# Regrouping the recurrent matmuls into one PSUM bank per half and gate, with two shared banks for the input projections, and new load and activation ordering

A Trainium2 kernel in raw Bass, reviewed for correctness before it was run.

## The reference

~~~python
import numpy as np
import jax
import jax.numpy as jnp
def _softmax(x, axis=-1):
    return jax.nn.softmax(x, axis=axis)
def _gelu(x):
    return jax.nn.gelu(x, approximate=True)
def _silu(x):
    return jax.nn.silu(x)
def _sigmoid(x):
    return jax.nn.sigmoid(x)
def _layernorm(x, axis=-1, eps=1e-05):
    m = jnp.mean(x, axis=axis, keepdims=True)
    v = jnp.var(x, axis=axis, keepdims=True)
    return (x - m) / jnp.sqrt(v + eps)
def _scatter_add(tgt, idx, src, axis=0):
    return tgt.at[idx].add(src)
def _segment_sum(src, seg, n):
    return jax.ops.segment_sum(src, seg, n)
kernel_name = 'mk_cond_resid_d1_seqx_r2_0a40cd'
def setup_inputs(seed: int=0):
    np.random.seed(seed)
    _w = jnp.asarray
    def _rec_inputs():
        import jax
        import jax.numpy as jnp
        _rk = jax.random.key(seed)
        x = -0.000125 + 0.9999 * jax.random.normal(jax.random.fold_in(_rk, 1), (8, 512, 512), jnp.float32)
        _lenS = 512 - jax.random.randint(jax.random.fold_in(_rk, 7), (8,), 0, max(1, 512 // 4) + 1, jnp.int32)
        _lenS2 = 512 - jax.random.randint(jax.random.fold_in(_rk, 8), (8,), 0, max(1, 512 // 4) + 1, jnp.int32)
        cond_1024 = -0.00493535 + 1.00056 * jax.random.normal(jax.random.fold_in(_rk, 11), (8, 512), jnp.float32)
        return (x, cond_1024)
    x, cond_1024 = _rec_inputs()
    def _L0_cond_setup():
        import jax, jax.numpy as jnp
        import numpy as np
        INPUT_DIM = 512
        LATENT_DIM = 512
        key = jax.random.key(seed)
        ks = jax.random.split(key, 8)
        B, T = (64, 256)
        concat_dim = INPUT_DIM + LATENT_DIM
        s = lambda fan_in: 1.0 / np.sqrt(fan_in)
        return {'x': jax.random.normal(ks[0], (B, T, INPUT_DIM), dtype=jnp.float32), 'h0': jax.random.normal(ks[1], (B, LATENT_DIM), dtype=jnp.float32), 'w_W': jax.random.uniform(ks[2], (concat_dim, 2 * LATENT_DIM), jnp.float32, -s(concat_dim), s(concat_dim)), 'w_b': jax.random.uniform(ks[3], (2 * LATENT_DIM,), jnp.float32, -s(concat_dim), s(concat_dim)), 'wx_W': jax.random.uniform(ks[4], (INPUT_DIM, LATENT_DIM), jnp.float32, -s(INPUT_DIM), s(INPUT_DIM)), 'wx_b': jax.random.uniform(ks[5], (LATENT_DIM,), jnp.float32, -s(INPUT_DIM), s(INPUT_DIM)), 'wh_W': jax.random.uniform(ks[6], (LATENT_DIM, LATENT_DIM), jnp.float32, -s(LATENT_DIM), s(LATENT_DIM)), 'wh_b': jax.random.uniform(ks[7], (LATENT_DIM,), jnp.float32, -s(LATENT_DIM), s(LATENT_DIM))}
    _L0_cond_all = _L0_cond_setup()
    _L0_cond_in = {k: v for k, v in _L0_cond_all.items() if k in ('w_W', 'w_b', 'wx_W', 'wx_b', 'wh_W', 'wh_b')}
    del _L0_cond_all
    return {'x': x, 'cond_1024': cond_1024, 'L0_cond_w_W': _L0_cond_in['w_W'], 'L0_cond_w_b': _L0_cond_in['w_b'], 'L0_cond_wx_W': _L0_cond_in['wx_W'], 'L0_cond_wx_b': _L0_cond_in['wx_b'], 'L0_cond_wh_W': _L0_cond_in['wh_W'], 'L0_cond_wh_b': _L0_cond_in['wh_b']}
def reference(x, cond_1024, L0_cond_w_W, L0_cond_w_b, L0_cond_wx_W, L0_cond_wx_b, L0_cond_wh_W, L0_cond_wh_b):
    import jax
    import jax.numpy as jnp
    def _L0_cond_ref(x, h0, w_W, w_b, wx_W, wx_b, wh_W, wh_b):
        import jax, jax.numpy as jnp
        import numpy as np
        INPUT_DIM = 512
        LATENT_DIM = 512
        xT = jnp.swapaxes(x, 0, 1)
        def step(h, x_t):
            fused = jax.nn.sigmoid(jnp.concatenate([x_t, h], axis=-1) @ w_W + w_b)
            hidden_state, output_state = jnp.split(fused, 2, axis=-1)
            memory_state = x_t @ wx_W + wx_b + hidden_state * (h @ wh_W + wh_b)
            h_new = output_state * h + (1.0 - output_state) * jnp.tanh(memory_state)
            return (h_new, h_new)
        _, hs = jax.lax.scan(step, h0, xT)
        return jnp.swapaxes(hs, 0, 1)
    x = x + _L0_cond_ref(x, cond_1024, L0_cond_w_W, L0_cond_w_b, L0_cond_wx_W, L0_cond_wx_b, L0_cond_wh_W, L0_cond_wh_b)
    return x
_drawn_inputs = setup_inputs
def setup_inputs(seed=0):
    import zlib
    import numpy as np
    out = dict(_drawn_inputs(seed))
    spreads = {}
    factors = {'L0_cond_w_b': 25.789, 'L0_cond_wx_b': 2.765, 'L0_cond_wh_b': 5.617}
    for name, (base, spread) in spreads.items():
        noise = np.random.default_rng([zlib.crc32(name.encode()), seed]).standard_normal(out[name].shape)
        drawn = base * np.exp(spread * noise) if base else spread * noise
        out[name] = jnp.asarray(drawn.astype(out[name].dtype))
    for name, factor in factors.items():
        out[name] = (out[name] * factor).astype(out[name].dtype)
    return out
~~~

## The kernel before

This version passed the check below.

~~~python
import concourse.bass as bass
from concourse import mybir
from contextlib import ExitStack
F32 = mybir.dt.float32
ALU = mybir.AluOpType
ACT = mybir.ActivationFunctionType
P = 128
Q = 32
def build(nc, x, h0, w_h, w_x, b_x, b_h, out):
    KC, T, B = x.shape[1], x.shape[2], x.shape[3]
    GATES = 3
    R, M, Z = range(GATES)
    HALVES = 2
    HC = KC // HALVES
    HB = HC * B
    STEPS = 16
    RING = 4
    BLOCKS = T // STEPS
    TOK = STEPS * B
    UNITS = HALVES * GATES * HC
    S = STEPS - 1
    TILES = P // Q
    COLS = GATES * P
    x_list = [(u, k) for u in range(UNITS) for k in range(KC)]
    X_EACH = len(x_list) // STEPS
    X_UNITS = RING * X_EACH // KC
    X_ENDS = [[u for u, k in x_list[X_EACH * s:X_EACH * (s + 1)] if k == KC - 1] for s in range(STEPS)]
    RM_A = (0, P, 0)
    RM_B = (P, P, 1)
    Z_A = (2 * P, P // 2, 2)
    Z_B = (2 * P + P // 2, P // 2, 3)
    GROUP_BANKS = 4
    WX_PARTS = 6
    PAIR = 2
    TRI = 3
    REGION = HB * TRI
    HALF = REGION + 2
    ctx = ExitStack()
    with ctx:
        def sb(name, shape, dt=F32):
            return ctx.enter_context(nc.sbuf_tensor(name, shape, dt))
        def sem(name):
            return ctx.enter_context(nc.semaphore(name))
        def halves(name):
            return [sem(f"{name}{o}") for o in range(HALVES)]
        x_sb = sb("x_sb", [P, KC, T * B])
        x_next = sb("x_next", [P, RING, KC, TOK])
        wx_step = sb("wx_step", [P, RING, X_EACH, P])
        wx = sb("wx", [P, UNITS, KC, P])
        wh = sb("wh", [P, KC, TILES, COLS])
        bias_x = sb("bias_x", [P, UNITS])
        bias_h = sb("bias_h", [P, KC])
        xg = sb("xg", [P, 2, STEPS, UNITS, B])
        h_0 = sb("h_0", [P, KC, B])
        h = sb("h", [P, RING, HALVES, HALF])
        y = sb("y", [P, 2, KC, STEPS, B])
        turned = sb("turned", [P, HALVES, GATES, HC, Q])
        add = sb("add", [P, 2, HALVES, GATES, HB, PAIR])
        pre_r = sb("pre_r", [P, HALVES, HB])
        pre_z = sb("pre_z", [P, HALVES, HB])
        m_by = sb("m_by", [P, HALVES, HB, PAIR])
        m_pre = sb("m_pre", [P, HALVES, HB, PAIR])
        h_by = sb("h_by", [P, HALVES, HB, TRI])
        warm = sb("warm", [P, KC])
        ps = ctx.enter_context(nc.psum_tensor("ps", [P, 8, 512], F32))
        X_BANK = 4
        def h_of(s, k):
            o, ci = divmod(k, HC)
            at = 1 + TRI * B * ci + 1
            return h[:, s % RING, o, at:at + TRI * (B - 1) + 1:TRI]
        def product_of(o, g):
            return turned[:, o, g, :, 0:B]
        def x_of(par, o, g):
            return add[:, par, o, g, :, 1].rearrange("p (c b) -> p c b", b=B)
        bias_loaded = sem("bias_loaded")
        h0_loaded = sem("h0_loaded")
        wh_loaded = sem("wh_loaded")
        wx_loaded = [sem(f"wx_loaded{i}") for i in range(WX_PARTS)]
        x0_loaded = sem("x0_loaded")
        x_loaded = sem("x_loaded")
        x_next_loaded = [sem(f"x_next_loaded{r}") for r in range(RING)]
        wx_step_loaded = [sem(f"wx_step_loaded{r}") for r in range(RING)]
        y_stored = sem("y_stored")
        start_h = sem("start_h")
        ps_cleared = sem("ps_cleared")
        constants = sem("constants")
        rm_a_done = sem("rm_a_done")
        z_a_done = sem("z_a_done")
        rm_b_done = sem("rm_b_done")
        z_b_done = sem("z_b_done")
        rm_a_turned = sem("rm_a_turned")
        z_a_turned = sem("z_a_turned")
        rm_b_turned = sem("rm_b_turned")
        z_b_turned = sem("z_b_turned")
        x_product = sem("x_product")
        x_used = [sem(f"x_used{r}") for r in range(RING - 1)]
        r_summed = halves("r_summed")
        z_summed = halves("z_summed")
        r_ready = halves("r_ready")
        z_ready = halves("z_ready")
        m_pre_ready = halves("m_pre_ready")
        tanh_ready = halves("tanh_ready")
        h_ready = halves("h_ready")
        x_placed = sem("x_placed")
        hm_ready = halves("hm_ready")
        xg_ready = sem("xg_ready")
        xg_turned = sem("xg_turned")
        y_added = sem("y_added")
        y_taken = sem("y_taken")
        block = ctx.enter_context(nc.Block())
        def held(eng, value):
            return value if isinstance(value, int) else eng.snap(value)
        @block.sync
        def _(sp):
            sp.sem_inc(y_stored, 2 * 16)
            x_flat = x.rearrange("p c t b -> p c (t b)")
            out_flat = out.rearrange("p c t b -> p c (t b)")
            wx_flat = w_x.rearrange("p u k n -> p (u k) n")
            sp.dma_start(x_sb[:, :, 0:TOK], x_flat[:, :, 0:TOK]).then_inc(x0_loaded, 16)
            for i in range(WX_PARTS):
                us = slice(i * UNITS // WX_PARTS, (i + 1) * UNITS // WX_PARTS)
                sp.dma_start(wx[:, us], w_x[:, us]).then_inc(wx_loaded[i], 16)
                if i == 0:
                    sp.dma_start(bias_x[:, :], b_x).then_inc(bias_loaded, 16)
                    sp.dma_start(bias_h[:, :], b_h).then_inc(bias_loaded, 16)
                    sp.dma_start(h_0[:, :, :], h0).then_inc(h0_loaded, 16)
            for k in range(KC):
                sp.dma_start(wh[:, k], w_h[:, k]).then_inc(wh_loaded, 16)
            def load_wx(s):
                sp.dma_start(wx_step[:, s % RING], wx_flat[:, s * X_EACH:(s + 1) * X_EACH])\
                    .then_inc(wx_step_loaded[s % RING], 16)
            for r in range(RING):
                load_wx(r)
                sp.dma_start(x_next[:, r], x_flat[:, :, TOK:2 * TOK]).then_inc(x_next_loaded[r], 16)
            sp.dma_start(x_sb[:, :, TOK:2 * TOK], x_flat[:, :, TOK:2 * TOK]).then_inc(x_loaded, 16)
            with sp.Fori(0, BLOCKS) as i:
                after = sp.snap((i + 2) % BLOCKS)
                cols = bass.ds(sp.snap(after * TOK), TOK)
                sp.wait_ge(x_loaded, sp.snap(i * 16 + 16))
                sp.dma_start(x_sb[:, :, cols], x_flat[:, :, cols]).then_inc(x_loaded, 16)
                for s in range(STEPS):
                    if s % RING == 0:
                        turn = sp.snap(i * (STEPS // RING) + (s // RING + 1))
                    if s % RING < RING - 1:
                        sp.wait_ge(x_used[s % RING], turn)
                    else:
                        sp.wait_ge(x_product, sp.snap(i * UNITS + (s // RING + 1) * X_UNITS + UNITS))
                    load_wx((s + RING) % STEPS)
                    if s >= STEPS - RING:
                        sp.dma_start(x_next[:, s % RING], x_flat[:, :, cols]).then_inc(x_next_loaded[s % RING], 16)
                sp.wait_ge(y_added, sp.snap(i * STEPS + 2 * STEPS))
                sp.sem_inc(y_taken, 1)
                sp.dma_start(out_flat[:, :, bass.ds(sp.snap(i * TOK), TOK)],
                             y[:, bass.ds(sp.snap(i % 2), 1)].rearrange("p a c t b -> p (a c) (t b)"))\
                    .then_inc(y_stored, 16)
            sp.wait_ge(x_loaded, (BLOCKS + 1) * 16)
            for r in range(RING):
                sp.wait_ge(wx_step_loaded[r], (T // RING + 1) * 16)
                sp.wait_ge(x_next_loaded[r], (BLOCKS + 1) * 16)
            sp.wait_ge(y_stored, 16 * (BLOCKS + 2))
        @block.tensor
        def _(pe):
            def x_product_of(u, k, w, moving):
                for j in range(TILES):
                    at = slice(Q * j, Q * (j + 1))
                    mm = pe.matmul(ps[at, X_BANK + u % X_UNITS, 0:TOK], w[:, at], moving,
                                   start=(k == 0), stop=(k == KC - 1), tile_position=(0, Q * j))
                if k == KC - 1:
                    mm.then_inc(x_product, 1)
                return mm
            def first_x_products():
                for u, k in x_list:
                    if k == 0 and u >= X_UNITS:
                        pe.wait_ge(xg_ready, u - X_UNITS + 1)
                    if k == 0 and u * WX_PARTS % UNITS == 0:
                        pe.wait_ge(wx_loaded[u * WX_PARTS // UNITS], 16)
                    x_product_of(u, k, wx[:, u, k, :], x_sb[:, k, 0:TOK])
            def x_products(i, s):
                pe.wait_ge(wx_step_loaded[s], held(pe, i * 16 + 16))
                pe.wait_ge(x_next_loaded[s], held(pe, (i // (STEPS // RING)) * 16 + 16))
                for n in range(X_EACH):
                    u, k = divmod(s * X_EACH + n, KC)
                    if k == 0:
                        pe.wait_ge(xg_ready, held(pe, i * X_UNITS + (UNITS - X_UNITS + u + 1)))
                    last = x_product_of(u, k, wx_step[:, s, n, :], x_next[:, s, k, :])
                if s < RING - 1:
                    last.then_inc(x_used[s], 1)
            def products(group, half, s):
                at, cols, bank = group
                for k in range(half * HC, (half + 1) * HC):
                    for j in range(TILES):
                        mm = pe.matmul(ps[Q * j:Q * j + B, bank, 0:cols], h_of(s - 1, k),
                                       wh[:, k, j, at:at + cols], start=(k == 0), stop=(k == KC - 1),
                                       tile_position=(0, Q * j))
                return mm
            def step(t0, s):
                nxt = held(pe, t0 + (s + 1))
                pe.wait_ge(h_ready[0], nxt)
                products(RM_A, 0, s)
                products(RM_B, 0, s)
                pe.wait_ge(h_ready[1], nxt)
                products(RM_A, 1, s).then_inc(rm_a_done, 1)
                products(Z_A, 0, s)
                products(Z_A, 1, s).then_inc(z_a_done, 1)
                products(RM_B, 1, s).then_inc(rm_b_done, 1)
                pe.wait_ge(z_b_turned, nxt)
                products(Z_B, 0, s)
                products(Z_B, 1, s).then_inc(z_b_done, 1)
            pe.wait_ge(x0_loaded, 16)
            first_x_products()
            pe.wait_ge(wh_loaded, KC * 16)
            pe.wait_ge(ps_cleared, 1)
            with nc.Fori(0, T // RING, engines=(mybir.EngineType.PE,), hint_back_edge=True) as i:
                t0 = pe.snap(i * RING)
                for s in range(RING):
                    step(t0, s)
                    x_products(i, s)
        @block.scalar
        def _(act):
            def empty(u, which, unit0):
                act.wait_ge(bias_loaded, 2 * 16)
                act.wait_ge(x_product, unit0 + (u + 1))
                dst = xg[:, which, :, u, :].rearrange("p a t b -> p (a t) b")
                act.activation(dst, ps[:, X_BANK + u % X_UNITS, 0:TOK].rearrange("p (t b) -> p t b", b=B),
                               ACT.Identity, bias=bias_x[:, u:u + 1]).then_inc(xg_ready, 1)
            def place_x(which, s):
                dst = add[:, s % 2].rearrange("p o g i w -> p (o g i) w")[:, :, 1]
                act.activation(dst, xg[:, which, s].rearrange("p a u b -> p (a u b)"), ACT.Copy).then_inc(x_placed, 1)
            def reset(o, nxt):
                act.wait_ge(r_summed[o], nxt)
                act.activation(m_by[:, o, :, 1], pre_r[:, o, :], ACT.Sigmoid).then_inc(r_ready[o], 1)
            def update(o, nxt):
                act.wait_ge(z_summed[o], nxt)
                act.activation(h_by[:, o, :, 2], pre_z[:, o, :], ACT.Sigmoid).then_inc(z_ready[o], 1)
            def new(o, s, nxt):
                act.wait_ge(m_pre_ready[o], nxt)
                n_twice = h[:, (s - 1) % RING, o, 1:1 + REGION].rearrange("p (i w) -> p i w", w=TRI)[:, :, 0::2]
                act.activation(n_twice, m_pre[:, o, :, 1].unsqueeze(2).to_broadcast([P, HB, 2]), ACT.Tanh)\
                    .then_inc(tanh_ready[o], 1)
            def step(t0, s, this, other, unit0):
                nxt = held(act, t0 + (s + 1))
                reset(0, nxt)
                update(0, nxt)
                new(0, s, nxt)
                reset(1, nxt)
                update(1, nxt)
                new(1, s, nxt)
                for u in X_ENDS[s]:
                    empty(u, other, unit0)
                if s < S:
                    place_x(this, s + 1)
                else:
                    act.wait_ge(xg_ready, unit0 + UNITS)
                    act.sem_inc(xg_turned, 1)
                    place_x(other, 0)
            act.wait_ge(bias_loaded, 2 * 16)
            act.activation(warm[:, :], bias_h[:, :], ACT.Sigmoid)
            for u in range(UNITS):
                empty(u, slice(0, 1), 0)
            act.wait_ge(xg_ready, UNITS)
            place_x(slice(0, 1), 0)
            with nc.Fori(0, BLOCKS, engines=(mybir.EngineType.Activation,), hint_back_edge=True) as i:
                t0 = act.snap(i * STEPS)
                this = bass.ds(act.snap(i % 2), 1)
                other = bass.ds(act.snap((i + 1) % 2), 1)
                unit0 = act.snap(i * UNITS + UNITS)
                for s in range(STEPS):
                    step(t0, s, this, other, unit0)
        @block.vector
        def _(dve):
            def turn(bank, o, g0, g1):
                cols = (g1 - g0) * HC * Q
                return dve.transpose(turned[:, o, g0:g1].rearrange("p g c q -> p (g c) q"),
                                     ps[:, bank, 0:cols].rearrange("p (c q) -> p c q", q=Q))
            def sum_r(o, par, nxt):
                dve.tensor_tensor(pre_r[:, o].rearrange("p (c b) -> p c b", b=B), product_of(o, R), x_of(par, o, R),
                                  ALU.add).then_inc(r_summed[o], 1)
            def sum_z(o, par, nxt):
                dve.tensor_tensor(pre_z[:, o].rearrange("p (c b) -> p c b", b=B), product_of(o, Z), x_of(par, o, Z),
                                  ALU.add).then_inc(z_summed[o], 1)
            def mix_m(o, par, nxt):
                dve.wait_ge(r_ready[o], nxt)
                dve.wait_ge(hm_ready[o], nxt)
                dve.tensor_tensor_scan(m_pre[:, o].rearrange("p i w -> p (i w)"),
                                       m_by[:, o].rearrange("p i w -> p (i w)"),
                                       add[:, par, o, M].rearrange("p i w -> p (i w)"), 0.0, ALU.mult, ALU.add)\
                    .then_inc(m_pre_ready[o], 1)
            def mix_h(o, s, nxt):
                dve.wait_ge(tanh_ready[o], nxt)
                dve.wait_ge(z_ready[o], nxt)
                dve.tensor_tensor_scan(h[:, s % RING, o, 0:REGION], h_by[:, o].rearrange("p i w -> p (i w)"),
                                       h[:, (s - 1) % RING, o, 1:1 + REGION], 0.0, ALU.mult, ALU.add)\
                    .then_inc(h_ready[o], 1)
            def step(t0, i, s):
                nxt = held(dve, t0 + (s + 1))
                par = s % 2
                if s % RING == 0:
                    dve.wait_ge(y_added, held(dve, t0 + (s + STEPS)))
                dve.wait_ge(rm_a_done, nxt)
                turn(0, 0, R, Z).then_inc(rm_a_turned, 1)
                dve.wait_ge(rm_a_turned, nxt)
                dve.wait_ge(x_placed, nxt)
                sum_r(0, par, nxt)
                dve.wait_ge(z_a_done, nxt)
                turn(2, 0, Z, GATES).then_inc(z_a_turned, 1)
                dve.wait_ge(z_a_turned, nxt)
                sum_z(0, par, nxt)
                mix_m(0, par, nxt)
                dve.wait_ge(rm_b_done, nxt)
                turn(1, 1, R, Z).then_inc(rm_b_turned, 1)
                dve.wait_ge(rm_b_turned, nxt)
                sum_r(1, par, nxt)
                mix_h(0, s, nxt)
                dve.wait_ge(z_b_done, nxt)
                turn(3, 1, Z, GATES).then_inc(z_b_turned, 1)
                dve.wait_ge(z_b_turned, held(dve, t0 + (s + 2)))
                sum_z(1, par, nxt)
                mix_m(1, par, nxt)
                mix_h(1, s, nxt)
            dve.sem_inc(z_b_turned, 1)
            dve.memset(ps[:, 0:GROUP_BANKS, :], 0.0).then_inc(ps_cleared, 1)
            dve.memset(m_by[:, :, :, :], 0.0).then_inc(constants, 1)
            dve.memset(h_by[:, :, :, :], 0.0).then_inc(constants, 1)
            dve.memset(h[:, :, :, :], 0.0).then_inc(start_h, 1)
            dve.wait_ge(constants, 2)
            dve.memset(h_by[:, :, :, 1], -1.0).then_inc(constants, 1)
            dve.wait_ge(constants, 3)
            dve.wait_ge(ps_cleared, 1)
            dve.wait_ge(h0_loaded, 16)
            dve.wait_ge(start_h, 1)
            for o in range(HALVES):
                for ci in range(HC):
                    start = dve.tensor_copy(h_of(S, HC * o + ci), h_0[:, HC * o + ci, :])
                    start.then_inc(h_ready[o] if ci == HC - 1 else start_h, 1)
            dve.wait_ge(start_h, 1 + HALVES)
            with nc.Fori(0, BLOCKS, engines=(mybir.EngineType.DVE,), hint_back_edge=True) as i:
                t0 = dve.snap(i * STEPS)
                for s in range(STEPS):
                    step(t0, i, s)
        @block.gpsimd
        def _(pool):
            def hidden(o, par, nxt):
                pool.wait_ge(rm_b_turned if o else rm_a_turned, nxt)
                pool.tensor_tensor(add[:, par, o, M, :, 0].rearrange("p (c b) -> p c b", b=B), product_of(o, M),
                                   bias_h[:, HC * o:HC * (o + 1)].unsqueeze(2).to_broadcast([P, HC, B]), ALU.add)\
                    .then_inc(hm_ready[o], 1)
            def add_x(s, t0, which, after):
                if s == 0:
                    pool.wait_ge(y_stored, held(pool, t0 + 16))
                pool.wait_ge(h_ready[0], after)
                pool.wait_ge(h_ready[1], after)
                at = s * B
                cols = slice(t0 * B + at, t0 * B + at + B) if isinstance(t0, int) else bass.ds(t0 * B + at, B)
                hs = h[:, s % RING, :, 1:1 + REGION].rearrange("p o (c b w) -> p o c b w", b=B, w=TRI)[:, :, :, :, 1]
                pool.tensor_tensor(y[:, which, :, s, :].rearrange("p a (o c) b -> p (a o) c b", c=HC),
                                   x_sb[:, :, cols].rearrange("p (o c) b -> p o c b", c=HC), hs, ALU.add)\
                    .then_inc(y_added, 1)
            def step(t0, s, which):
                nxt = held(pool, t0 + (s + 1))
                for o in range(HALVES):
                    hidden(o, s % 2, nxt)
                add_x(s, t0, which, held(pool, t0 + (s + 2)))
            pool.sem_inc(y_added, STEPS)
            pool.wait_ge(bias_loaded, 2 * 16)
            pool.wait_ge(x0_loaded, 16)
            with nc.Fori(0, BLOCKS, engines=(mybir.EngineType.Pool,), hint_back_edge=True) as i:
                t0 = pool.snap(i * STEPS)
                which = bass.ds(pool.snap(i % 2), 1)
                pool.wait_ge(x_loaded, pool.snap(i * 16 + 16))
                for s in range(STEPS):
                    step(t0, s, which)
def kernel(x, cond_1024, L0_cond_w_W, L0_cond_w_b, L0_cond_wx_W, L0_cond_wx_b, L0_cond_wh_W, L0_cond_wh_b):
    import numpy as np
    import concourse.bacc as bacc
    from concourse.bass_utils import run_bass_kernel_spmd
    x, cond = np.asarray(x), np.asarray(cond_1024)
    w_W, wx_W, wh_W = np.asarray(L0_cond_w_W), np.asarray(L0_cond_wx_W), np.asarray(L0_cond_wh_W)
    w_b, wx_b, wh_b = np.asarray(L0_cond_w_b), np.asarray(L0_cond_wx_b), np.asarray(L0_cond_wh_b)
    B, T, D = x.shape
    KC = D // P
    J = P // Q
    def by_partition(a, axis):
        a = np.moveaxis(a, axis, 0)
        a = a.reshape(J, KC, Q, *a.shape[1:]).swapaxes(1, 2)
        return a.reshape(P, KC, *a.shape[3:])
    def gates(rz, m):
        return [rz[..., 0:D], m, rz[..., D:2 * D]]
    rows_h = by_partition(np.stack(gates(w_W[D:], wh_W), 1), 0)
    rows_x = by_partition(np.stack(gates(w_W[:D], wx_W), 1), 0)
    to_h = rows_h.reshape(P, KC, 3, J, 2, KC // 2, Q).transpose(0, 1, 3, 2, 4, 5, 6)
    h_cols = np.concatenate([to_h[:, :, :, g, o].reshape(P, KC, J, -1)
                             for g, o in ((slice(0, 2), 0), (slice(0, 2), 1), (2, 0), (2, 1))], 3)
    arrays = {
        "x": np.ascontiguousarray(by_partition(x, 2).transpose(0, 1, 3, 2)),
        "h0": np.ascontiguousarray(by_partition(cond, 1)),
        "w_h": np.ascontiguousarray(h_cols),
        "w_x": np.ascontiguousarray(rows_x.reshape(P, KC, 3, J, 2, KC // 2, Q).transpose(0, 4, 2, 5, 1, 3, 6)
                                    .reshape(P, 3 * KC, KC, P)),
        "b_x": np.ascontiguousarray(by_partition(np.stack(gates(w_b, wx_b), 1), 0).reshape(P, 2, KC // 2, 3)
                                    .transpose(0, 1, 3, 2).reshape(P, 3 * KC)),
        "b_h": np.ascontiguousarray(by_partition(wh_b, 0)),
    }
    nc = bacc.Bacc("TRN2", target_bir_lowering=False, num_devices=1)
    args = {n: nc.dram_tensor(f"in_{n}", a.shape, F32, kind="ExternalInput").ap() for n, a in arrays.items()}
    out = nc.dram_tensor("out_h", (P, KC, T, B), F32, kind="ExternalOutput").ap()
    build(nc, out=out, **args)
    r = run_bass_kernel_spmd(nc, [{f"in_{n}": a for n, a in arrays.items()}], core_ids=[0])
    got = r.results[0]["out_h"]
    got = got.reshape(J, Q, KC, T, B).transpose(4, 3, 0, 2, 1)
    return np.ascontiguousarray(got.reshape(B, T, D))
~~~

## The change

Each of the six (half, gate) products gets its own PSUM bank, accumulation group and done/turned semaphores. The vector engine can then transpose and sum a gate as soon as that gate is ready, and the tensor engine can start four groups on the first half of the state. To free the banks, the three rotating input-projection units share two banks, tracked by per-position `xg_free` semaphores. The input slice is now waited for by the sync engine before it issues the matching weight load, so the tensor engine waits on one load semaphore per step. The second half's tanh moves ahead of its update sigmoid.

~~~diff
--- before.py
+++ after.py
@@ -24,13 +24,11 @@
     x_list = [(u, k) for u in range(UNITS) for k in range(KC)]
     X_EACH = len(x_list) // STEPS
     X_UNITS = RING * X_EACH // KC
     X_ENDS = [[u for u, k in x_list[X_EACH * s:X_EACH * (s + 1)] if k == KC - 1] for s in range(STEPS)]
-    RM_A = (0, P, 0)
-    RM_B = (P, P, 1)
-    Z_A = (2 * P, P // 2, 2)
-    Z_B = (2 * P + P // 2, P // 2, 3)
-    GROUP_BANKS = 4
+    GROUP = HC * Q
+    GROUP_BANKS = HALVES * GATES
+    X_BANKS = [GROUP_BANKS, GROUP_BANKS + 1, GROUP_BANKS]
     WX_PARTS = 6
     PAIR = 2
     TRI = 3
     REGION = HB * TRI
@@ -62,9 +60,8 @@
         m_pre = sb("m_pre", [P, HALVES, HB, PAIR])
         h_by = sb("h_by", [P, HALVES, HB, TRI])
         warm = sb("warm", [P, KC])
         ps = ctx.enter_context(nc.psum_tensor("ps", [P, 8, 512], F32))
-        X_BANK = 4
         def h_of(s, k):
             o, ci = divmod(k, HC)
             at = 1 + TRI * B * ci + 1
             return h[:, s % RING, o, at:at + TRI * (B - 1) + 1:TRI]
@@ -83,16 +80,14 @@
         y_stored = sem("y_stored")
         start_h = sem("start_h")
         ps_cleared = sem("ps_cleared")
         constants = sem("constants")
-        rm_a_done = sem("rm_a_done")
-        z_a_done = sem("z_a_done")
-        rm_b_done = sem("rm_b_done")
-        z_b_done = sem("z_b_done")
-        rm_a_turned = sem("rm_a_turned")
-        z_a_turned = sem("z_a_turned")
-        rm_b_turned = sem("rm_b_turned")
-        z_b_turned = sem("z_b_turned")
+        r_done = halves("r_done")
+        m_done = halves("m_done")
+        z_done = halves("z_done")
+        r_turned = halves("r_turned")
+        m_turned = halves("m_turned")
+        z_turned = halves("z_turned")
         x_product = sem("x_product")
         x_used = [sem(f"x_used{r}") for r in range(RING - 1)]
         r_summed = halves("r_summed")
         z_summed = halves("z_summed")
@@ -102,9 +97,9 @@
         tanh_ready = halves("tanh_ready")
         h_ready = halves("h_ready")
         x_placed = sem("x_placed")
         hm_ready = halves("hm_ready")
-        xg_ready = sem("xg_ready")
+        xg_free = [sem(f"xg_free{u}") for u in range(X_UNITS)]
         xg_turned = sem("xg_turned")
         y_added = sem("y_added")
         y_taken = sem("y_taken")
         block = ctx.enter_context(nc.Block())
@@ -129,10 +124,12 @@
             def load_wx(s):
                 sp.dma_start(wx_step[:, s % RING], wx_flat[:, s * X_EACH:(s + 1) * X_EACH])\
                     .then_inc(wx_step_loaded[s % RING], 16)
             for r in range(RING):
+                sp.dma_start(x_next[:, r], x_flat[:, :, TOK:2 * TOK]).then_inc(x_next_loaded[r], 16)
+            for r in range(RING):
+                sp.wait_ge(x_next_loaded[r], 16)
                 load_wx(r)
-                sp.dma_start(x_next[:, r], x_flat[:, :, TOK:2 * TOK]).then_inc(x_next_loaded[r], 16)
             sp.dma_start(x_sb[:, :, TOK:2 * TOK], x_flat[:, :, TOK:2 * TOK]).then_inc(x_loaded, 16)
             with sp.Fori(0, BLOCKS) as i:
                 after = sp.snap((i + 2) % BLOCKS)
                 cols = bass.ds(sp.snap(after * TOK), TOK)
@@ -144,11 +141,12 @@
                     if s % RING < RING - 1:
                         sp.wait_ge(x_used[s % RING], turn)
                     else:
                         sp.wait_ge(x_product, sp.snap(i * UNITS + (s // RING + 1) * X_UNITS + UNITS))
-                    load_wx((s + RING) % STEPS)
                     if s >= STEPS - RING:
                         sp.dma_start(x_next[:, s % RING], x_flat[:, :, cols]).then_inc(x_next_loaded[s % RING], 16)
+                        sp.wait_ge(x_next_loaded[s % RING], sp.snap(i * 16 + 32))
+                    load_wx((s + RING) % STEPS)
                 sp.wait_ge(y_added, sp.snap(i * STEPS + 2 * STEPS))
                 sp.sem_inc(y_taken, 1)
                 sp.dma_start(out_flat[:, :, bass.ds(sp.snap(i * TOK), TOK)],
                              y[:, bass.ds(sp.snap(i % 2), 1)].rearrange("p a c t b -> p (a c) (t b)"))\
@@ -162,68 +160,84 @@
         def _(pe):
             def x_product_of(u, k, w, moving):
                 for j in range(TILES):
                     at = slice(Q * j, Q * (j + 1))
-                    mm = pe.matmul(ps[at, X_BANK + u % X_UNITS, 0:TOK], w[:, at], moving,
+                    mm = pe.matmul(ps[at, X_BANKS[u % X_UNITS], 0:TOK], w[:, at], moving,
                                    start=(k == 0), stop=(k == KC - 1), tile_position=(0, Q * j))
                 if k == KC - 1:
                     mm.then_inc(x_product, 1)
                 return mm
             def first_x_products():
                 for u, k in x_list:
-                    if k == 0 and u >= X_UNITS:
-                        pe.wait_ge(xg_ready, u - X_UNITS + 1)
+                    if k == 0 and u >= X_UNITS - 1:
+                        last = max(v for v in range(u) if X_BANKS[v % X_UNITS] == X_BANKS[u % X_UNITS])
+                        pe.wait_ge(xg_free[last % X_UNITS], last // X_UNITS + 1)
                     if k == 0 and u * WX_PARTS % UNITS == 0:
                         pe.wait_ge(wx_loaded[u * WX_PARTS // UNITS], 16)
                     x_product_of(u, k, wx[:, u, k, :], x_sb[:, k, 0:TOK])
-            def x_products(i, s):
-                pe.wait_ge(wx_step_loaded[s], held(pe, i * 16 + 16))
-                pe.wait_ge(x_next_loaded[s], held(pe, (i // (STEPS // RING)) * 16 + 16))
+            def x_products(loaded, free, again, s):
+                pe.wait_ge(wx_step_loaded[s], loaded)
                 for n in range(X_EACH):
                     u, k = divmod(s * X_EACH + n, KC)
                     if k == 0:
-                        pe.wait_ge(xg_ready, held(pe, i * X_UNITS + (UNITS - X_UNITS + u + 1)))
+                        if u == 0:
+                            pe.wait_ge(xg_free[2], free)
+                        elif u == 1:
+                            pe.wait_ge(xg_free[1], free)
+                        else:
+                            pe.wait_ge(xg_free[0], again)
                     last = x_product_of(u, k, wx_step[:, s, n, :], x_next[:, s, k, :])
                 if s < RING - 1:
                     last.then_inc(x_used[s], 1)
-            def products(group, half, s):
-                at, cols, bank = group
+            def products(o, g, half, s, start):
+                bank = GATES * o + g
+                at = GROUP * bank
                 for k in range(half * HC, (half + 1) * HC):
                     for j in range(TILES):
-                        mm = pe.matmul(ps[Q * j:Q * j + B, bank, 0:cols], h_of(s - 1, k),
-                                       wh[:, k, j, at:at + cols], start=(k == 0), stop=(k == KC - 1),
-                                       tile_position=(0, Q * j))
+                        mm = pe.matmul(ps[Q * j:Q * j + B, bank, 0:GROUP], h_of(s - 1, k),
+                                       wh[:, k, j, at:at + GROUP], start=(start and k % HC == 0),
+                                       stop=(not start and k % HC == HC - 1), tile_position=(0, Q * j))
                 return mm
-            def step(t0, s):
+            def step(i, t0, s):
+                nonlocal loaded, free, again
                 nxt = held(pe, t0 + (s + 1))
                 pe.wait_ge(h_ready[0], nxt)
-                products(RM_A, 0, s)
-                products(RM_B, 0, s)
+                products(0, R, 0, s, True)
+                products(0, M, 0, s, True)
+                if s == 0:
+                    loaded = held(pe, i * 16 + 16)
+                products(0, Z, 0, s, True)
+                if s == 0:
+                    free = held(pe, i + UNITS // X_UNITS)
+                    again = held(pe, i + (UNITS // X_UNITS + 1))
+                products(1, M, 0, s, True)
                 pe.wait_ge(h_ready[1], nxt)
-                products(RM_A, 1, s).then_inc(rm_a_done, 1)
-                products(Z_A, 0, s)
-                products(Z_A, 1, s).then_inc(z_a_done, 1)
-                products(RM_B, 1, s).then_inc(rm_b_done, 1)
-                pe.wait_ge(z_b_turned, nxt)
-                products(Z_B, 0, s)
-                products(Z_B, 1, s).then_inc(z_b_done, 1)
+                products(0, R, 1, s, False).then_inc(r_done[0], 1)
+                products(0, M, 1, s, False).then_inc(m_done[0], 1)
+                products(0, Z, 1, s, False).then_inc(z_done[0], 1)
+                products(1, R, 0, s, True)
+                products(1, R, 1, s, False).then_inc(r_done[1], 1)
+                products(1, M, 1, s, False).then_inc(m_done[1], 1)
+                products(1, Z, 0, s, True)
+                products(1, Z, 1, s, False).then_inc(z_done[1], 1)
+            loaded = free = again = None
             pe.wait_ge(x0_loaded, 16)
             first_x_products()
             pe.wait_ge(wh_loaded, KC * 16)
             pe.wait_ge(ps_cleared, 1)
             with nc.Fori(0, T // RING, engines=(mybir.EngineType.PE,), hint_back_edge=True) as i:
                 t0 = pe.snap(i * RING)
                 for s in range(RING):
-                    step(t0, s)
-                    x_products(i, s)
+                    step(i, t0, s)
+                    x_products(loaded, free, again, s)
         @block.scalar
         def _(act):
             def empty(u, which, unit0):
                 act.wait_ge(bias_loaded, 2 * 16)
                 act.wait_ge(x_product, unit0 + (u + 1))
                 dst = xg[:, which, :, u, :].rearrange("p a t b -> p (a t) b")
-                act.activation(dst, ps[:, X_BANK + u % X_UNITS, 0:TOK].rearrange("p (t b) -> p t b", b=B),
-                               ACT.Identity, bias=bias_x[:, u:u + 1]).then_inc(xg_ready, 1)
+                act.activation(dst, ps[:, X_BANKS[u % X_UNITS], 0:TOK].rearrange("p (t b) -> p t b", b=B),
+                               ACT.Identity, bias=bias_x[:, u:u + 1]).then_inc(xg_free[u % X_UNITS], 1)
             def place_x(which, s):
                 dst = add[:, s % 2].rearrange("p o g i w -> p (o g i) w")[:, :, 1]
                 act.activation(dst, xg[:, which, s].rearrange("p a u b -> p (a u b)"), ACT.Copy).then_inc(x_placed, 1)
             def reset(o, nxt):
@@ -236,43 +250,43 @@
                 act.wait_ge(m_pre_ready[o], nxt)
                 n_twice = h[:, (s - 1) % RING, o, 1:1 + REGION].rearrange("p (i w) -> p i w", w=TRI)[:, :, 0::2]
                 act.activation(n_twice, m_pre[:, o, :, 1].unsqueeze(2).to_broadcast([P, HB, 2]), ACT.Tanh)\
                     .then_inc(tanh_ready[o], 1)
-            def step(t0, s, this, other, unit0):
+            def step(i, t0, s, this, other, unit0):
                 nxt = held(act, t0 + (s + 1))
                 reset(0, nxt)
                 update(0, nxt)
                 new(0, s, nxt)
                 reset(1, nxt)
+                new(1, s, nxt)
                 update(1, nxt)
-                new(1, s, nxt)
                 for u in X_ENDS[s]:
                     empty(u, other, unit0)
                 if s < S:
                     place_x(this, s + 1)
                 else:
-                    act.wait_ge(xg_ready, unit0 + UNITS)
-                    act.sem_inc(xg_turned, 1)
+                    for p in range(X_UNITS):
+                        act.wait_ge(xg_free[p], held(act, i * (UNITS // X_UNITS) + 2 * (UNITS // X_UNITS)))
+                        act.sem_inc(xg_turned, 1)
                     place_x(other, 0)
             act.wait_ge(bias_loaded, 2 * 16)
             act.activation(warm[:, :], bias_h[:, :], ACT.Sigmoid)
             for u in range(UNITS):
                 empty(u, slice(0, 1), 0)
-            act.wait_ge(xg_ready, UNITS)
+            for p in range(X_UNITS):
+                act.wait_ge(xg_free[p], UNITS // X_UNITS)
             place_x(slice(0, 1), 0)
             with nc.Fori(0, BLOCKS, engines=(mybir.EngineType.Activation,), hint_back_edge=True) as i:
                 t0 = act.snap(i * STEPS)
                 this = bass.ds(act.snap(i % 2), 1)
                 other = bass.ds(act.snap((i + 1) % 2), 1)
                 unit0 = act.snap(i * UNITS + UNITS)
                 for s in range(STEPS):
-                    step(t0, s, this, other, unit0)
+                    step(i, t0, s, this, other, unit0)
         @block.vector
         def _(dve):
-            def turn(bank, o, g0, g1):
-                cols = (g1 - g0) * HC * Q
-                return dve.transpose(turned[:, o, g0:g1].rearrange("p g c q -> p (g c) q"),
-                                     ps[:, bank, 0:cols].rearrange("p (c q) -> p c q", q=Q))
+            def turn(o, g):
+                return dve.transpose(turned[:, o, g], ps[:, GATES * o + g, 0:GROUP].rearrange("p (c q) -> p c q", q=Q))
             def sum_r(o, par, nxt):
                 dve.tensor_tensor(pre_r[:, o].rearrange("p (c b) -> p c b", b=B), product_of(o, R), x_of(par, o, R),
                                   ALU.add).then_inc(r_summed[o], 1)
             def sum_z(o, par, nxt):
@@ -290,35 +304,38 @@
                 dve.wait_ge(z_ready[o], nxt)
                 dve.tensor_tensor_scan(h[:, s % RING, o, 0:REGION], h_by[:, o].rearrange("p i w -> p (i w)"),
                                        h[:, (s - 1) % RING, o, 1:1 + REGION], 0.0, ALU.mult, ALU.add)\
                     .then_inc(h_ready[o], 1)
-            def step(t0, i, s):
+            def step(t0, s):
                 nxt = held(dve, t0 + (s + 1))
                 par = s % 2
+                dve.wait_ge(r_done[0], nxt)
                 if s % RING == 0:
                     dve.wait_ge(y_added, held(dve, t0 + (s + STEPS)))
-                dve.wait_ge(rm_a_done, nxt)
-                turn(0, 0, R, Z).then_inc(rm_a_turned, 1)
-                dve.wait_ge(rm_a_turned, nxt)
+                turn(0, R).then_inc(r_turned[0], 1)
+                dve.wait_ge(m_done[0], nxt)
+                turn(0, M).then_inc(m_turned[0], 1)
                 dve.wait_ge(x_placed, nxt)
+                dve.wait_ge(r_turned[0], nxt)
                 sum_r(0, par, nxt)
-                dve.wait_ge(z_a_done, nxt)
-                turn(2, 0, Z, GATES).then_inc(z_a_turned, 1)
-                dve.wait_ge(z_a_turned, nxt)
+                dve.wait_ge(z_done[0], nxt)
+                turn(0, Z).then_inc(z_turned[0], 1)
+                dve.wait_ge(r_done[1], nxt)
+                turn(1, R).then_inc(r_turned[1], 1)
+                dve.wait_ge(z_turned[0], nxt)
                 sum_z(0, par, nxt)
                 mix_m(0, par, nxt)
-                dve.wait_ge(rm_b_done, nxt)
-                turn(1, 1, R, Z).then_inc(rm_b_turned, 1)
-                dve.wait_ge(rm_b_turned, nxt)
+                dve.wait_ge(m_done[1], nxt)
+                turn(1, M).then_inc(m_turned[1], 1)
+                dve.wait_ge(r_turned[1], nxt)
                 sum_r(1, par, nxt)
                 mix_h(0, s, nxt)
-                dve.wait_ge(z_b_done, nxt)
-                turn(3, 1, Z, GATES).then_inc(z_b_turned, 1)
-                dve.wait_ge(z_b_turned, held(dve, t0 + (s + 2)))
+                dve.wait_ge(z_done[1], nxt)
+                turn(1, Z).then_inc(z_turned[1], 1)
+                mix_m(1, par, nxt)
+                dve.wait_ge(z_turned[1], nxt)
                 sum_z(1, par, nxt)
-                mix_m(1, par, nxt)
                 mix_h(1, s, nxt)
-            dve.sem_inc(z_b_turned, 1)
             dve.memset(ps[:, 0:GROUP_BANKS, :], 0.0).then_inc(ps_cleared, 1)
             dve.memset(m_by[:, :, :, :], 0.0).then_inc(constants, 1)
             dve.memset(h_by[:, :, :, :], 0.0).then_inc(constants, 1)
             dve.memset(h[:, :, :, :], 0.0).then_inc(start_h, 1)
@@ -335,13 +352,13 @@
             dve.wait_ge(start_h, 1 + HALVES)
             with nc.Fori(0, BLOCKS, engines=(mybir.EngineType.DVE,), hint_back_edge=True) as i:
                 t0 = dve.snap(i * STEPS)
                 for s in range(STEPS):
-                    step(t0, i, s)
+                    step(t0, s)
         @block.gpsimd
         def _(pool):
             def hidden(o, par, nxt):
-                pool.wait_ge(rm_b_turned if o else rm_a_turned, nxt)
+                pool.wait_ge(m_turned[o], nxt)
                 pool.tensor_tensor(add[:, par, o, M, :, 0].rearrange("p (c b) -> p c b", b=B), product_of(o, M),
                                    bias_h[:, HC * o:HC * (o + 1)].unsqueeze(2).to_broadcast([P, HC, B]), ALU.add)\
                     .then_inc(hm_ready[o], 1)
             def add_x(s, t0, which, after):
@@ -387,10 +404,9 @@
         return [rz[..., 0:D], m, rz[..., D:2 * D]]
     rows_h = by_partition(np.stack(gates(w_W[D:], wh_W), 1), 0)
     rows_x = by_partition(np.stack(gates(w_W[:D], wx_W), 1), 0)
     to_h = rows_h.reshape(P, KC, 3, J, 2, KC // 2, Q).transpose(0, 1, 3, 2, 4, 5, 6)
-    h_cols = np.concatenate([to_h[:, :, :, g, o].reshape(P, KC, J, -1)
-                             for g, o in ((slice(0, 2), 0), (slice(0, 2), 1), (2, 0), (2, 1))], 3)
+    h_cols = to_h.transpose(0, 1, 2, 4, 3, 5, 6).reshape(P, KC, J, 3 * P)
     arrays = {
         "x": np.ascontiguousarray(by_partition(x, 2).transpose(0, 1, 3, 2)),
         "h0": np.ascontiguousarray(by_partition(cond, 1)),
         "w_h": np.ascontiguousarray(h_cols),
~~~

## The check

The check is the build for the chip, then a run in the instruction-level simulator with its race detector on. The run must end, and the outputs must be finite and agree with the reference within bounds. The ways it can end:

A. it passes
B. a data race: two accesses to the same memory (SBUF, PSUM or DRAM) that nothing orders, a PSUM bank conflict among them
C. a semaphore race: a wait that different increments can meet, or an increment or clear that is not ordered with a wait and can change what the wait sees
D. deadlock or hang: instructions wait on each other for ever, whether the build finds the cycle, the simulator stops, or the run times out
E. NaN or inf turns up in an output or on the way
F. wrong values: finite, but they differ from the reference by more than the check allows
G. a read of memory that was never written or still holds another tile's data, or an access out of bounds
H. the build refuses the kernel: no space, an operand or instruction that the hardware rules do not allow, or a check of the builder such as low-precision accumulation
I. the chip stops the program with an error

## The review, before the run

Sizes: KC=4, HC=2, HB=16, T=512, BLOCKS=32, UNITS=12, X_EACH=3, X_UNITS=3, GROUP=64, six state banks 0–5, `X_BANKS = [6, 7, 6]`.

**State banks, PE write after DVE read.** Bank is 3·o+g.
- Banks (0,R), (0,M) and (0,Z) restart after `h_ready[0]`. Before `mix_h(0)`, DVE has waited on `r_turned[0]`, on `z_turned[0]`, and on `hm_ready[0]`, which Pool raises only after `m_turned[0]`.
- Banks (1,R) and (1,Z) restart after `h_ready[1]`. Their transposes are waited for before `mix_h(1)`.
- Bank 4, (1,M), is the doubtful one. `products(1, M, 0, s, True)` runs after `h_ready[0]` only, and DVE does not wait on `m_turned[1]` before `mix_h(0)`. `turn(1, M)` does precede `mix_h(0)` in the DVE queue, so the order rests on in-order completion. The passing version already rests on that: PE reads the `ci == 0` start copy, whose increment goes to `start_h`, after seeing only `h_ready[0]` from the next copy.

**Accumulation flags.** Each group gets one first-half call with `True` (start at k=0) and one second-half call with `False` (stop at k=3). Four groups are open together, each in its own bank, so no start clears another's written bits. The memset covers `0:GROUP_BANKS`, six banks, so the partitions each transpose reads beyond the first 8 of a quadrant hold zero. It does not touch banks 6 and 7 while the first x products run.

**Banks 6 and 7.** Prologue, u=2..5:
- u=2 waits `xg_free[0]≥1`.
- u=3 waits `xg_free[2]≥1`.
- u=4 waits `xg_free[1]≥1`.
- u=5 waits `xg_free[0]≥2`.

Each is the previous occupant of that bank. After the prologue every `xg_free` is 4. In trip i:
- u=0 needs position 2 of trip i−1, value 4+i (`free`).
- u=1 needs position 1 of trip i−1, value 4+i (`free`).
- u=2 needs position 0 of the same trip, value 5+i (`again`).

All three match. At the block end ACT waits 4i+8, which is its own count.

**Deadlock.** u=2 starts in PE step 2. Unit 0 ends as the first product of x step 1, and ACT empties it at the end of step 1. That needs no step-2 work from DVE or PE. Unit 1 finishes in x step 2 before the wait for u=2. Unit 2 is emptied at ACT step 3, before the next trip's u=0 needs it. No cycle.

**x_next without a PE wait.** SP waits `x_next_loaded[r]` at 16 before the first `load_wx(r)`. At s≥12 it waits `i*16+32` before the load that feeds trip 4(i+1). PE's `wx_step_loaded[s] ≥ 16i+16` therefore implies the slice has landed. The slot is overwritten only after `x_used` or `x_product`, as before. Totals stay 33·16 and 129·16.

**DVE and ACT order.** `new(1)` needs `mix_m(1)`, which needs `reset(1)` and `hm_ready[1]`. `update(1)` needs `sum_z(1)`, now after `mix_m(1)` on DVE, matching ACT's order. `mix_h(1)` waits for both results. `new(1)` writes lanes 0 and 2 of the old h slot after `z_done[1]`, so PE has finished reading it. `new(0)` may overlap PE reads of lane 1 in that slot, but the bytes are disjoint, as in the passing version.

**Reused SBUF tiles.**
- `turned` M parts: `hm_ready[o]` is waited for before the next overwrite.
- `pre_r`, `pre_z`, `m_pre`: each reader's semaphore is waited for within the step.
- `add`: ACT has waited on both `m_pre_ready` and `z_summed` of the earlier same-parity step.
- `h` ring: the `y_added` wait keeps its value and only moves after `r_done[0]`.

**Layout.** `to_h.transpose(0, 1, 2, 4, 3, 5, 6)` gives (o, g, c, q), so offset 64·(3·o+g) is right. The 64-column transpose has the shape the old Z turn used.

**Build.** The `nonlocal` names are bound in the enclosing function, the changed call signatures match, and no old semaphore or `X_BANK` name remains. Sum order over k is unchanged, so numerics hold.

Least trust: reuse of bank 4 on `h_ready[0]`.

A 0.86, B 0.06, C 0.02, D 0.02, E 0.005, F 0.015, G 0.005, H 0.01, I 0.005

Forecast: A

## The result

The version passed the check. It also gave the right result on a Trainium2 chip.

## Why

**Six state banks.** With GATES = 3, half o and gate g use bank 3·o+g, so the state products own banks 0 to 5. Tensor starts a bank again after `h_ready[0]` or `h_ready[1]`, so the transpose that read it must come before the `mix_h` that raises that count.

Five banks have an explicit wait.
- (0,R) and (0,Z): `dve.wait_ge(r_turned[0], nxt)` and `dve.wait_ge(z_turned[0], nxt)` stand before `mix_h(0, s, nxt)`.
- (0,M): `mix_m(0, par, nxt)` waits on `hm_ready[0]`, which Pool raises only after `m_turned[0]`.
- (1,R) and (1,Z): both transposes are waited for before `mix_h(1, s, nxt)`, and both banks restart after `h_ready[1]`.

Bank 4, (1,M), has no such wait. `products(1, M, 0, s, True)` needs only `h_ready[0]`, and vector waits neither on `m_turned[1]` nor on the `hm_ready[1]` that Pool raises after it before `mix_h(0)`. The order comes from the vector queue: `turn(1, M)` stands before `mix_h(0)`, and the increment of `h_ready[0]` comes when `mix_h(0)` completes. The run with the race detector accepted this. Moving `turn(1, M)` below `mix_h(0)` would let tensor restart the bank under the transpose (not run).

**Accumulation.** Four groups are open at once: (0,R), (0,M), (0,Z) and (1,M). The PSUM page of the Trainium skill says that a starting matmul clears the written-bits of its whole bank on the quadrants it writes. Each open group has its own bank, so none clears another. `start=(start and k % HC == 0)` starts a group only in the first-half call. Dropping `start and` would restart at k = 2 and lose the first half of the sum (not run).

**Banks 6 and 7.** `X_BANKS` is [6, 7, 6], so positions 0 and 2 share bank 6. The prologue leaves each `xg_free` at 4. In trip i:
- unit 0 waits `xg_free[2]` ≥ i+4, position 2 of the trip before;
- unit 1 waits `xg_free[1]` ≥ i+4, its own last use;
- unit 2 waits `xg_free[0]` ≥ i+5, position 0 of this trip.

Giving unit 2 the value `free` would let its wait pass before ACT had emptied unit 0 of this trip, so nothing would order tensor's write of bank 6 after that read (not run). Giving unit 0 the value `again` would hang. In tensor order the wait of unit 0 comes first and the products of unit 2 later; ACT's `empty` of unit 2 needs those products, and the wait needs that `empty` (not run).

**Input slices.** Tensor no longer waits on `x_next_loaded`. SP does, before it issues the weight load: `sp.wait_ge(x_next_loaded[s % RING], sp.snap(i * 16 + 32))` precedes `load_wx((s + RING) % STEPS)`. The prologue gives 16 and blocks 0 to i give 16 each, which makes 16i+32. Each slot's weight load for trip 4(i+1) is therefore issued after that slot's slice has landed, and tensor waits for that load. The DMA page of the Trainium skill says that two DMAs on one queue are not ordered; the SP wait does not rest on such an order.

**ACT and vector order.** `new(1)` now precedes `update(1)` on ACT, and `mix_m(1)` precedes `sum_z(1)` on vector. `mix_h(1)` waits for both `tanh_ready[1]` and `z_ready[1]`, so values do not depend on which comes first.

**Not settled.** No run isolates bank 4 or any other single place; the pass and the chip result cover the whole kernel together.

## On a chip

The simulator pass leaves open whether the restart of bank 4 on `h_ready[0]` holds under the chip's own timing, since it rests on the vector queue's order and not on a wait for `m_turned[1]`. The PSUM page of the Trainium skill says that a tensor write meeting a vector read in one bank and quadrant raises an error and spoils data; the reported chip result was right, which fits with no such collision but does not prove one impossible.

## The review in hindsight

The forecast was right. The deciding step was to list, for each of the six banks, the transpose that must finish before the `h_ready` count that reopens it, and to single out bank 4 as the only one without a wait. The written-out counts for `free`, `again` and `i*16+32` closed the other serious doubts.

One argument is thinner than it reads. "The passing version already rests on that" points to the start copies, which are a vector write followed by a tensor read. Bank 4 is a vector read followed by a tensor write. For the old bank of this half the earlier kernel had an explicit `dve.wait_ge(rm_b_turned, nxt)` before `mix_h(0)`, so the change did remove a wait there. The precedent shows that in-order completion on vector was accepted by the check, and that was enough, but the review should have said that the older bank was guarded.

## What to carry to other kernels

When a change splits one group over several PSUM banks, list for each bank the last read and the event that lets the next write begin, and look for the bank whose read is no longer waited for. When several units share a bank in rotation, write out for each unit which earlier unit held the bank, and check whether the wait must count the trip before or the same trip. When a wait moves from the consumer to the engine that issues a later DMA, check that the engine waits for the first load before issuing the DMA the consumer does wait for.
